# A change to a kernel

A Trainium2 kernel in raw Bass. Each change is traced through the code before it is run; then its result is given, and at the end why.

## The inputs

From the reference program:

~~~python
kernel_name = 'mk_xattn_seq_d2_seqx_r4_78b9ad'
~~~

The reference program's inputs, by name, type and shape:

~~~text
x: float32 [16, 128, 512]
ctx_2048: float32 [16, 128, 512]
L0_xattn_ln1_w: float32 [512]
L0_xattn_ln1_b: float32 [512]
L0_xattn_ln2_w: float32 [512]
L0_xattn_ln2_b: float32 [512]
L0_xattn_maa_x: float32 [512]
L0_xattn_maa_w1: float32 [512, 160]
L0_xattn_maa_w2: float32 [5, 32, 512]
L0_xattn_maa_stack: float32 [5, 512]
L0_xattn_time_decay: float32 [512]
L0_xattn_decay_w1: float32 [512, 64]
L0_xattn_decay_w2: float32 [64, 512]
L0_xattn_faaaa: float32 [32, 16]
L0_xattn_Wr: float32 [512, 512]
L0_xattn_Wk: float32 [512, 512]
L0_xattn_Wv: float32 [512, 512]
L0_xattn_Wg: float32 [512, 512]
L0_xattn_Wo: float32 [512, 512]
L0_xattn_gn_w: float32 [512]
L0_xattn_gn_b: float32 [512]
L0_xattn_ffn_maa_k: float32 [512]
L0_xattn_ffn_maa_r: float32 [512]
L0_xattn_ffn_Wk: float32 [512, 512]
L0_xattn_ffn_Wr: float32 [512, 512]
L0_xattn_ffn_Wv: float32 [512, 512]
L1_xattn_ln1_scale: float32 [512]
L1_xattn_ln1_offset: float32 [512]
L1_xattn_wq1: float32 [512, 2048]
L1_xattn_bq1: float32 [2048]
L1_xattn_wk1: float32 [512, 2048]
L1_xattn_bk1: float32 [2048]
L1_xattn_wv1: float32 [512, 2048]
L1_xattn_bv1: float32 [2048]
L1_xattn_wo1: float32 [2048, 512]
L1_xattn_bo1: float32 [512]
L1_xattn_bias_k1: float32 [1, 1, 16, 128]
L1_xattn_bias_v1: float32 [1, 1, 16, 128]
L1_xattn_ln2_scale: float32 [512]
L1_xattn_ln2_offset: float32 [512]
L1_xattn_wq2: float32 [512, 2048]
L1_xattn_bq2: float32 [2048]
L1_xattn_wk2: float32 [512, 2048]
L1_xattn_bk2: float32 [2048]
L1_xattn_wv2: float32 [512, 2048]
L1_xattn_bv2: float32 [2048]
L1_xattn_wo2: float32 [2048, 512]
L1_xattn_bo2: float32 [512]
L1_xattn_bias_k2: float32 [1, 1, 16, 128]
L1_xattn_bias_v2: float32 [1, 1, 16, 128]
L1_xattn_ln_mlp_scale: float32 [512]
L1_xattn_ln_mlp_offset: float32 [512]
L1_xattn_w_fc1: float32 [512, 2048]
L1_xattn_b_fc1: float32 [2048]
L1_xattn_w_fc2: float32 [2048, 512]
L1_xattn_b_fc2: float32 [512]
~~~

## The kernel

This version passes the check below. Parts that the changes do not touch are left out, as marked.

~~~python
import math
from contextlib import ExitStack
import numpy as np
import concourse.bass as bass
from concourse import mybir
ALU = mybir.AluOpType
ACT = mybir.ActivationFunctionType
AX = mybir.AxisListType.X
F32 = mybir.dt.float32
FR = mybir.dt.float32r
P = 128
B, L, E = 16, 128, 512
EC = E // P
NQ = B // 4
QT = 4 * L
# ... lines 16 to 45 left out
def layernorm_dve(v, x4, xn4, stats, mv, std, rstd, bn_done, stats_ready, std_ready, xn0_ready, n, link):
# ... lines 47 to 49 left out
    for b in range(4):
        v.tensor_scalar(xn4[:, b, :], x4[:, b, :], mv[:, b, 0:1], rstd[:, b:b + 1], ALU.subtract,
                        ALU.mult).then_inc(xn0_ready, 1)
def time_mix(nc, io, x2):
    J = 6
    MIX = [None, 1, 3, 0, 2, 4]
    STEPS = 32
    with ExitStack() as ctx:
# ... lines 58 to 94 left out
        xf = sb("xf", [P, EC, QT])
        x_hi = sb("x_hi", [P, EC, QT], FR)
        x_lo = sb("x_lo", [P, EC, QT], FR)
# ... lines 98 to 118 left out
        xf_ready, hi_ready, split_ready, x_used = sem("xf_ready"), sem("hi_ready"), sem("split_ready"), sem("x_used")
# ... lines 120 to 123 left out
        v_hi_ready, v_split_ready = sem("v_hi_ready"), sem("v_split_ready")
        ruk_ready, bonus_full, bonus_used = sem("ruk_ready"), sem("bonus_full"), sem("bonus_used")
        vb_full, s0_set, scanned = sem("vb_full"), sem("s0_set"), sem("scanned")
        rs_ready, rs_used, att_ready = sem("rs_ready"), sem("rs_used"), sem("att_ready")
        g_full, g_ready = sem("g_full"), sem("g_ready")
        cent_full, cent_out, var_full, gstd_ready = sem("cent_full"), sem("cent_out"), sem("var_full"), sem("gstd_ready")
        grstd_ready, unpacked = sem("grstd_ready"), sem("unpacked")
        y_ready, y_hi_ready, y_split_ready, wo_full = sem("y_ready"), sem("y_hi_ready"), sem("y_split_ready"), sem("wo_full")
        def flat(tile):
            return tile[:, :, :, :].rearrange("p a b c -> p (a b c)")[:, 0:4 * QT].rearrange("p (a b) -> p a b", a=4)
        def quad3(ap):
            return ap.rearrange("p (b t) -> p b t", b=4)
        state = [flat(xn)[:, 0:2, :], flat(xn)[:, 2:4, :]]
        prod = [xf[:, 0:2, :], xf[:, 2:4, :], sx[:, 0:2, :], sx[:, 2:4, :]]
        y_hi = kk_fr[:, :, :, 1:L + 1]
        y_lo = vv_fr[:, :, :, 1:L + 1]
        dh = h5[0:64, :]
        h4 = ew[0:LORA, :]
        xnT = [pj[0], pj[1], mx[0], mx[1]]
        raw_lora1 = sx[:, 0:2, :].rearrange("p a b -> p (a b)")[:, 0:640].rearrange("p (c m) -> p c m", c=EC)
        raw_dec1 = sx[:, 2, 0:256].rearrange("p (c m) -> p c m", c=EC)
        raw_spread = flat(kk).rearrange("p a b -> p (a b)")
        raw_lora2 = wd[:].rearrange("p c b t -> p c (b t)")[0:96, :, :]
        FIRST = (("vec", vec), ("ident", ident), ("prev1", prev))
        CONSTS = (("head_sum", head_sum), ("centre", centre), ("head_mean4", head_mean4), ("unpack", unpack), ("pick_k", pick_k), ("dec2", dec2))
        N_CONST = 16 * (len(CONSTS) + 1)
        block = ctx.enter_context(nc.Block())
        def x_used_wait(engine, q, j, c):
            if c < EC - 1:
                engine.wait_ge(x_used, q * 15 + (j * 3 + c + 1))
            elif j == 0:
                engine.wait_ge(lora_full, q * 3 + 2)
            elif j == 1:
                engine.wait_ge(lora_full, q * 3 + 3)
            else:
                engine.wait_ge(f_full, q * 12 + (j - 1) * 4)
        def quads(engine, quad):
            quad(0, True, False)
            with engine.Fori(1, NQ - 1) as q:
                quad(q, False, False)
            quad(NQ - 1, False, True)
        @block.sync
        def _(sp):
            def load_x(q, b):
                sp.dma_start(xq[:, b, :], io["x"][bass.ds(q * 4 + b, 1)].rearrange("a t e -> (a t) e")).then_inc(x_in[b // 3], 16)
            for b in range(4):
                load_x(0, b)
            for name, tile in FIRST:
                sp.dma_start(tile[:], io[name]).then_inc(first_in, 16)
            sp.dma_start(raw_lora1, io["lora1"]).then_inc(first_in, 16)
            sp.dma_start(raw_dec1, io["dec1"]).then_inc(first_in, 16)
            sp.dma_start(rr[:], io["l0w"][0]).then_inc(rr_in, 16)
            sp.dma_start(lora2[:], io["lora2"][0:P, :]).then_inc(const_in, 16)
            sp.dma_start(raw_lora2, io["lora2r"]).then_inc(spread_in, 16)
            sp.dma_start(gg[:], io["l0w"][1]).then_inc(gg_in, 16)
            for name, tile in CONSTS:
                sp.dma_start(tile[:], io[name]).then_inc(const_in, 16)
            sp.dma_start(raw_spread, io["spread_v"]).then_inc(spread_in, 16)
            def quad(q, first, last):
                sp.dma_start(s0[:], io["s0"][bass.ds(q, 1)].rearrange("a p c d b -> (a p) c d b")).then_inc(quad_in, 16)
                if first:
                    for j in range(2, 5):
                        sp.wait_ge(w_ready, 3 + j)
                        sp.dma_start(gg[:], io["l0w"][j]).then_inc(gg_in, 16)
                if not last:
                    for b in range(4):
                        sp.wait_ge(vb_full, q * STEPS + 8 * (b + 1))
                        load_x(q + 1, b)
                sp.wait_ge(rs_used, q * STEPS + STEPS)
                sp.dma_start(rr[:], io["x"][bass.ds(q * 4, 4)].rearrange("b t e -> t b e")).then_inc(quad_in, 16)
                sp.wait_ge(res_added, q * 4 + 4)
                sp.dma_start(x2[bass.ds(q * 4, 4)].rearrange("b t e -> t b e"), rr[:]).then_inc(x2_out, 16)
            quads(sp, quad)
            sp.wait_ge(x2_out, NQ * 16 + 16)
        @block.gpsimd
        def _(gp):
            gp.memset(eps[:], EPS).then_inc(ready, 1)
            gp.memset(rest[:], 0.0).then_inc(x2_out, 16)
            def pack(s, m):
                hi, lo = (h5_split[32 * m:32 * m + 32, 0, :], h5_split[32 * m:32 * m + 32, 1, :]) if m < 4 else (
# ... lines 204 to 212 stand in the diff
                    pack(s, MIX[s + 2])
# ... lines 214 to 219 stand in the diff
                gp.memset(kk[:, :, :, 0:1], 1.0).then_inc(pad_ready, 1)
                for t in range(STEPS):
                    if t in (2, 3):
                        gp.wait_ge(bonus_full, q * 4 + (2 * t - 2))
                    if t >= 4:
                        gp.wait_ge(rs_used, q * STEPS + (t - 3))
                    gp.wait_ge(scanned, q * (3 * STEPS) + 3 * (t + 1))
                    g = t // 8
                    gp.tensor_tensor(prod[t % 4], state[t % 2], rr[:, g:g + 1, :].broadcast_to([P, 2, QT]), ALU.mult).then_inc(rs_ready, 1)
        @block.scalar
        def _(act):
            def split_w(j):
                if j == 0:
                    act.wait_ge(rr_in, 16)
                    raw = rr
                else:
                    act.wait_ge(gg_in, j * 16)
                    raw = gg
                act.activation(w_hi[:, j], raw[:], ACT.Copy).then_inc(w_hi_ready, 1)
            def roots(q):
                act.wait_ge(stats_ready, q + 1)
                act.activation(std[:, :], mv[:, :, 1], ACT.Sqrt, bias=eps[:]).then_inc(std_ready, 1)
            def quad(q, first, last):
                def hi(j, c):
                    act.wait_ge(xf_ready, q * (4 * J) + (4 * j + c + 1))
                    if j > 0:
                        x_used_wait(act, q, j - 1, c)
                    elif not first:
                        act.wait_ge(g_full, q * 4)
                    act.activation(x_hi[:, c, :], xf[:, c, :], ACT.Copy).then_inc(hi_ready, 1)
                def decay(f):
                    act.wait_ge(decay_full, q * 4 + (f + 1))
                    if first and f == 0:
                        act.wait_ge(ready, 2)
                    if f > 0:
                        act.wait_ge(decay_out, q * 8 + 2 * f)
                    else:
                        act.wait_ge(hl_lo, q * 2 + 2)
                    col = VEC["time_decay"] + f
                    act.activation(ew[:], pj[(1 + f) % 2][:], ACT.Exp, bias=vec[:, col:col + 1]).then_inc(decay_out, 1)
                    act.wait_ge(decay_out, q * 8 + (2 * f + 1))
                    act.activation(wd[:, f, :, 1:L], quad3(ew[:])[:, :, 0:L - 1], ACT.Exp, scale=-1.0).then_inc(decay_out, 1)
                def evacuate(j, f):
                    act.wait_ge(f_full, q * 12 + ((j - 2) * 4 + f + 1))
                    if j == 2:
                        if f == 0:
                            act.wait_ge(pack_in[0], q * 48 + 48)
                            act.wait_ge(pack_in[1], q * 144 + 144)
                        ins = act.activation(rr[:, f, :], vb[:, f, :], ACT.Copy)
                    elif j == 3:
                        ins = act.activation(kk[:, f, :, 1:L + 1], quad3(vb[:, f, :]), ACT.Copy)
                    else:
                        ins = act.activation(vv[:, f, :, 1:L + 1], quad3(vb[:, f, :]), ACT.Copy)
                    ins.then_inc(f_free, 1)
                def value_hi(c):
                    act.wait_ge(f_free, q * 12 + (8 + c + 1))
                    act.activation(quad3(v_hi[:, c, :]), vv[:, c, :, 0:L], ACT.Copy).then_inc(v_hi_ready, 1)
                def normalised(c):
                    act.wait_ge(xnT_full, q * 4 + (c + 1))
                    act.activation(xn[:, c, :, 1:L + 1], quad3(xnT[c][:]), ACT.Identity,
                                   bias=vec[:, VEC["ln1_b"] + c:VEC["ln1_b"] + c + 1],
                                   scale=vec[:, VEC["ln1_w"] + c:VEC["ln1_w"] + c + 1]).then_inc(xn_ready, 1)
                def gate(f):
                    act.wait_ge(g_full, q * 4 + (f + 1))
                    act.activation(gg[:, f, :], pj[1][:], ACT.Silu).then_inc(g_ready, 1)
                def square(f):
                    act.wait_ge(cent_full, q * 4 + (f + 1))
                    act.activation(ew[:], mx[f % 2][:], ACT.Square).then_inc(cent_out, 1)
                    w = VEC["gn_w"] + f
                    act.activation(vv[:, f, :, 1:L + 1], quad3(mx[f % 2][:]), ACT.Identity, scale=vec[:, w:w + 1]).then_inc(cent_out, 1)
                def deviation(f):
                    act.wait_ge(var_full, q * 4 + (f + 1))
                    act.activation(grs[:], pj[0][:, 0:P], ACT.Sqrt, bias=eps[:]).then_inc(gstd_ready, 1)
                def gated_hi(f):
                    act.wait_ge(y_ready, q * 8 + (2 * f + 2))
                    act.activation(y_hi[:, f], vv[:, f, :, 1:L + 1], ACT.Copy).then_inc(y_hi_ready, 1)
                normalised(0)
                normalised(1)
                hi(0, 0)
                normalised(2)
                hi(0, 1)
                normalised(3)
                hi(0, 2)
                hi(0, 3)
# ... lines 304 to 317 left out
                if first:
                    split_w(1)
                    act.wait_ge(spread_in, 32)
                    act.activation(spread_v[:].rearrange("p a b -> p (a b)"), raw_spread, ACT.Copy).then_inc(w_hi_ready, 1)
                for c in range(3):
                    hi(2, c)
                act.wait_ge(lora_full, q * 3 + 3)
                act.wait_ge(hl_lo, q * 2 + 1)
                act.activation(dh, pj[0][0:64, :], ACT.Tanh).then_inc(lora_out, 1)
                hi(2, 3)
                if first:
                    split_w(2)
                for j in range(2, 5):
                    for c in range(3):
                        hi(j + 1, c)
                        if j == 2:
                            decay(c)
                    for f in range(EC):
                        evacuate(j, f)
                        if j == 4 and f == 0:
                            act.wait_ge(pad_ready, q * 2 + 1)
                            value_hi(0)
                    hi(j + 1, 3)
                    if j == 2:
                        decay(3)
                    if first and j < 4:
                        split_w(j + 1)
                for c in range(1, EC):
                    value_hi(c)
                act.wait_ge(quad_in, q * 32 + 16)
                for t in range(STEPS):
                    act.wait_ge(vb_full, q * STEPS + (t + 1))
                    d = 2 * (t % 8)
                    act.activation(vb[:, 2 * (t % 2):2 * (t % 2) + 2, 0:QT:L], s0[:, t // 8, d:d + 2, :], ACT.Copy).then_inc(s0_set, 1)
                    for f in range(3):
                        if t == 8 * f + 11:
                            gate(f)
                        if t == 8 * f + 12:
                            square(f)
                        if t == 8 * f + 14:
                            deviation(f)
                        if t == 8 * f + 17:
                            gated_hi(f)
                gated_hi(2)
                gate(3)
                square(3)
                if not last:
                    roots(q + 1)
                deviation(3)
                gated_hi(3)
            act.wait_ge(first_in, 16 * (len(FIRST) + 2))
            act.activation(lora1[0][:], raw_lora1, ACT.Copy).then_inc(w_hi_ready, 1)
            act.activation(dec1[0][:], raw_dec1, ACT.Copy).then_inc(w_hi_ready, 1)
            act.wait_ge(ready, 1)
            roots(0)
            split_w(0)
            act.wait_ge(first_in, 16 * (len(FIRST) + 2))
            quads(act, quad)
        @block.vector
        def _(v):
            def split_w(j):
                v.wait_ge(w_hi_ready, (3, 5, 7, 8, 9)[j])
                v.tensor_tensor(w_lo[:, j], (gg if j else rr)[:], w_hi[:, j], ALU.subtract).then_inc(w_ready, 1)
            def norm_stats(q, b):
                if b == 0:
                    v.wait_ge(x_in[0], q * 48 + 48)
                elif b == 3:
                    v.wait_ge(x_in[1], q * 16 + 16)
                v.bn_stats(stats[:, b, :], xq[:, b, :]).then_inc(ln_step, 1)
            def norm_aggregate(q):
                v.wait_ge(ln_step, q * 5 + 4)
                v.memset(rstd[:, :], 1.0)
                for b in range(4):
                    ins = v.bn_aggr(mv[:, b, :], stats[:, b, :])
                ins.then_inc(stats_ready, 1)
            def norm_apply(q):
                v.wait_ge(std_ready, q + 1)
                v.reciprocal(rstd[:, :], std[:, :]).then_inc(ln_step, 1)
                v.wait_ge(ln_step, q * 5 + 5)
                for b in range(4):
# ... lines 398 to 406 stand in the diff
                def bonus(c):
                    v.wait_ge(bonus_full, q * 4 + (c + 1))
                    v.wait_ge(v_split_ready, q * 4 + (c + 1))
                    v.tensor_tensor(vv[:, c, :, 1:L + 1], quad3((pj[0], pj[1], mx[1], pj[0])[c][:]), vv[:, c, :, 1:L + 1],
                                    ALU.mult).then_inc(bonus_used, 1)
                def add_bonus(f):
                    v.wait_ge(rs_used, q * STEPS + 8 * (f + 1))
                    v.wait_ge(bonus_used, q * 4 + (f + 1))
                    v.tensor_tensor(vv[:, f, :, 1:L + 1], quad3(mx[f % 2][:]), vv[:, f, :, 1:L + 1], ALU.add).then_inc(att_ready, 1)
                def inverse(f):
                    v.wait_ge(gstd_ready, q * 4 + (f + 1))
                    v.reciprocal(grs[:], grs[:]).then_inc(grstd_ready, 1)
                def gated(f):
                    v.wait_ge(unpacked, q * 4 + (f + 1))
                    v.wait_ge(cent_out, q * 8 + (2 * f + 2))
                    v.tensor_tensor(vv[:, f, :, 1:L + 1], vv[:, f, :, 1:L + 1], quad3(pj[0][:]), ALU.mult).then_inc(y_ready, 1)
                    b_ = VEC["gn_b"] + f
                    v.wait_ge(g_ready, q * 4 + (f + 1))
                    v.wait_ge(y_ready, q * 8 + (2 * f + 1))
                    v.scalar_tensor_tensor(out=vv[:, f, :, 1:L + 1], in0=vv[:, f, :, 1:L + 1], scalar=vec[:, b_:b_ + 1],
                                           in1=quad3(gg[:, f, :]), op0=ALU.add, op1=ALU.mult).then_inc(y_ready, 1)
                def gated_lo(f):
                    v.wait_ge(y_hi_ready, q * 4 + (f + 1))
                    v.tensor_tensor(y_lo[:, f], vv[:, f, :, 1:L + 1], y_hi[:, f], ALU.subtract).then_inc(y_split_ready, 1)
                v.tensor_copy(xn[:, :, :, 0], prev[:, :, bass.ds(q * 4, 4)]).then_inc(sx_ready, 1)
                v.wait_ge(sx_ready, q * 5 + 1)
                for c in range(EC):
                    v.wait_ge(xn_ready, q * 4 + (c + 1))
                    v.tensor_tensor(quad3(sx[:, c, :]), xn[:, c, :, 0:L], xn[:, c, :, 1:L + 1], ALU.subtract).then_inc(sx_ready, 1)
                    if c == 0:
                        v.wait_ge(xnT_full, q * 4 + 4)
                    m = VEC["maa_x"] + c
# ... lines 439 to 447 stand in the diff
                v.tensor_tensor(h5_split[0:LORA, 3, :], h4, h5_split[0:LORA, 2, :], ALU.subtract).then_inc(hl_lo, 1)
                if first:
                    v.wait_ge(w_hi_ready, 4)
                    v.tensor_tensor(lora2p[32:64], raw_lora2[32:64], lora2p[32:64], ALU.subtract).then_inc(w_ready, 1)
                for j in range(1, J):
                    for c in range(EC):
                        s = VEC["stack%d" % MIX[j]] + c
                        n = (j - 1) * 4 + c
                        v.wait_ge(split_ready, q * (4 * J) + (4 * (j - 1) + c + 1))
# ... lines 457 to 468 stand in the diff
                for c in range(EC):
                    u = VEC["faaaa"] + c
# ... lines 471 to 477 stand in the diff
                    g = t // 8
                    pair = vb[:, 2 * (t % 2):2 * (t % 2) + 2, :]
                    pair4 = pair.rearrange("p d (b t) -> p d b t", b=4)
                    v.wait_ge(s0_set, q * STEPS + (t + 1))
                    v.tensor_tensor(pair4, pair4, kk[:, g:g + 1, :, 0:L].broadcast_to([P, 2, 4, L]), ALU.mult).then_inc(scanned, 1)
                    if t >= 2:
                        v.wait_ge(rs_ready, q * STEPS + (t - 1))
                    v.wait_ge(scanned, q * (3 * STEPS) + (3 * t + 1))
                    for d in range(2):
                        v.tensor_tensor_scan(state[t % 2][:, d, :], wd[:, g].rearrange("p b t -> p (b t)"), pair[:, d, :], 0.0,
                                             ALU.mult, ALU.add).then_inc(scanned, 1)
                    if t == 0:
                        bonus(0)
                    if 1 <= t <= 3:
                        value_lo(t)
                    if t in (2, 3):
                        bonus(t - 1)
                    if t == 5:
                        bonus(3)
                    for f in range(3):
                        if t == 8 * f + 10:
                            add_bonus(f)
                        if t == 8 * f + 14:
                            inverse(f)
                        if t == 8 * f + 15:
                            gated(f)
                        if t == 8 * f + 17:
                            gated_lo(f)
                if not last:
                    for b in range(3):
                        norm_stats(q + 1, b)
                gated_lo(2)
                add_bonus(3)
                if not last:
                    norm_stats(q + 1, 3)
                    norm_aggregate(q + 1)
                inverse(3)
                gated(3)
                gated_lo(3)
                if not last:
                    norm_apply(q + 1)
                v.wait_ge(quad_in, q * 32 + 32)
                for b in range(4):
                    v.wait_ge(wo_full, q * 4 + (b + 1))
                    v.tensor_tensor(rr[:, b, :], rr[:, b, :], vb[:, b, :], ALU.add).then_inc(res_added, 1)
            v.memset(std[:], 1.0)
            for b in range(4):
                norm_stats(0, b)
            norm_aggregate(0)
            v.wait_ge(w_hi_ready, 2)
            v.tensor_tensor(lora1[1][:], raw_lora1, lora1[0][:], ALU.subtract).then_inc(w_ready, 1)
            v.tensor_tensor(dec1[1][:], raw_dec1, dec1[0][:], ALU.subtract).then_inc(w_ready, 1)
            norm_apply(0)
            split_w(0)
            v.wait_ge(first_in, 16 * (len(FIRST) + 2))
            v.wait_ge(w_ready, 3)
            quads(v, quad)
        @block.tensor
        def _(pe):
            def quad(q, first, last):
                def mix(j, c):
                    if j >= J:
                        return
                    n = (j - 1) * 4 + c
                    if n >= 2:
                        pe.wait_ge(mx_free, q * 20 + (n - 1))
                    if j == 1:
                        lhs, rhs = lora2[32:64, c * P:(c + 1) * P], h5[32:64, :]
                    else:
                        if c == 0 and j == 2:
                            pe.wait_ge(pack_in[0], q * 48 + 48)
                        elif c == 0:
                            pe.wait_ge(pack_in[1], q * 144 + 144)
                        lhs, rhs = lora2p[:, j - 2, c * P:(c + 1) * P], packed[:, j - 2, :]
                    pe.matmul(mx[n % 2][:], lhs, rhs, start=True, stop=True).then_inc(mx_full, 1)
                def stage(j, c):
                    start, last_c = c == 0, c == EC - 1
                    if first and start:
                        pe.wait_ge(w_ready, (2, 2, 3, 5, 6)[j])
                    pe.wait_ge(split_ready, q * (4 * J) + (4 * j + c + 1))
                    x = (x_hi[:, c, :], x_lo[:, c, :])
# ... lines 559 to 617 left out
                def gate(f, half):
                    if half == 0:
                        if f == 0:
                            pe.wait_ge(bonus_used, q * 4 + 2)
                            pe.wait_ge(split_ready, q * (4 * J) + 4 * J)
# ... lines 623 to 626 left out
                    for c in (2 * half, 2 * half + 1):
                        ins = mm3(pe, pj[1][:], [t[:, 3, c, f * P:(f + 1) * P] for t in (w_hi, w_lo)], (x_hi[:, c, :], x_lo[:, c, :]),
# ... lines 629 to 655 left out
                for b in range(4):
                    pe.wait_ge(xn0_ready, q * 4 + (b + 1))
                    for c in range(EC):
                        ins = pe.transpose(xnT[c][:, b * P:(b + 1) * P], xf[:, b, c * P:(c + 1) * P], ident[:])
# ... lines 660 to 732 left out
def channel_mix(nc, io, x2, x3):
    with ExitStack() as ctx:
# ... lines 735 to 756 left out
        xf = [sb("xk", [P, EC, QT]), sb("xr", [P, EC, QT])]
        x_hi = [sb("xk_hi", [P, EC, QT], FR), sb("xr_hi", [P, EC, QT], FR)]
        x_lo = [sb("xk_lo", [P, EC, QT], FR), sb("xr_lo", [P, EC, QT], FR)]
# ... lines 760 to 770 left out
        sx_ready, xf_ready, hi_ready, split_ready = sem("sx_ready"), sem("xf_ready"), sem("hi_ready"), sem("split_ready")
# ... lines 772 to 796 left out
        def _(gp):
            gp.memset(eps[:], EPS).then_inc(ready, 1)
            gp.memset(rest[:], 0.0).then_inc(x3_out, 16)
        @block.scalar
        def _(act):
# ... lines 802 to 813 left out
            def mix_hi(q, j):
                for c in range(EC):
                    act.wait_ge(xf_ready, q * 8 + (4 * j + c + 1))
                    act.activation(x_hi[j][:, c, :], xf[j][:, c, :], ACT.Copy).then_inc(hi_ready, 1)
            def square(q):
# ... lines 819 to 821 left out
                for c in range(EC):
                    act.wait_ge(k2_ready, q * 4 + (c + 1))
                    act.activation(k2_hi[:, c, :], xf[0][:, c, :], ACT.Copy).then_inc(k2_hi_ready, 1)
# ... lines 825 to 848 left out
        def _(v):
            def split_w(j):
                v.wait_ge(w_hi_ready, j + 1)
                v.tensor_tensor(w_lo[:, j], raw[j][:], w_hi[:, j], ALU.subtract).then_inc(w_ready, 1)
# ... lines 853 to 860 left out
            def shift(q):
                v.tensor_copy(xn[:, :, :, 0], prev[:, :, bass.ds(q * 4, 4)]).then_inc(prev_ready, 1)
                v.wait_ge(prev_ready, q + 1)
                for c in range(EC):
                    v.wait_ge(xn_ready, q * 4 + (c + 1))
                    v.tensor_tensor(sx[:, c, :].rearrange("p (b t) -> p b t", b=4), xn[:, c, :, 0:L],
                                    xn[:, c, :, 1:L + 1], ALU.subtract).then_inc(sx_ready, 1)
            def mix(q, j, name):
                for c in range(EC):
                    v.wait_ge(sx_ready, q * 4 + (c + 1))
                    m = VEC[name] + c
                    v.scalar_tensor_tensor(out=xf[j][:, c, :].rearrange("p (b t) -> p b t", b=4),
                                           in0=sx[:, c, :].rearrange("p (b t) -> p b t", b=4), scalar=vec[:, m:m + 1],
                                           in1=xn[:, c, :, 1:L + 1], op0=ALU.mult, op1=ALU.add).then_inc(xf_ready, 1)
                for c in range(EC):
                    v.wait_ge(hi_ready, q * 8 + (4 * j + c + 1))
                    v.tensor_tensor(x_lo[j][:, c, :], xf[j][:, c, :], x_hi[j][:, c, :], ALU.subtract).then_inc(split_ready, 1)
            def square(q):
                for c in range(EC):
                    v.wait_ge(relu_ready, q * 4 + (c + 1))
                    v.tensor_tensor(xf[0][:, c, :], relu[:, c, :], relu[:, c, :], ALU.mult).then_inc(k2_ready, 1)
                for c in range(EC):
                    v.wait_ge(k2_hi_ready, q * 4 + (c + 1))
                    v.tensor_tensor(k2_lo[:, c, :], xf[0][:, c, :], k2_hi[:, c, :], ALU.subtract).then_inc(k2_split_ready, 1)
# ... lines 885 to 913 left out
        def _(pe):
# ... lines 915 to 920 left out
            def keys(q, read=None):
                for f in range(EC):
                    if read is not None:
                        pe.wait_ge(gated, read + (f + 1))
                    for c in range(EC):
                        pe.wait_ge(split_ready, q * 8 + (c + 1))
                        ins = mm3(pe, mm[:, f, :], (w_hi[:, 0, c, f * P:(f + 1) * P], w_lo[:, 0, c, f * P:(f + 1) * P]),
                                  (x_hi[0][:, c, :], x_lo[0][:, c, :]), c == 0, c == EC - 1)
                    ins.then_inc(k_full, 1)
            def receptances(q):
                for b in range(4):
                    for c in range(EC):
                        pe.wait_ge(split_ready, q * 8 + (4 + c + 1))
                        ins = mm3(pe, tr[:, b, :], (x_hi[1][:, c, b * P:(b + 1) * P], x_lo[1][:, c, b * P:(b + 1) * P]),
# ... lines 935 to 958 left out
def cross_attend(nc, io, x3, out):
# ... lines 960 to 966 left out
    with ExitStack() as ctx:
# ... lines 968 to 1127 left out
        def _(gp):
            gp.memset(eps[:], EPS).then_inc(ready, 1)
            def value_bias(i):
                gp.wait_ge(dv_in, 16 * (i + 1))
                if i > 0:
                    gp.wait_ge(v_out, i * 4)
                gp.tensor_tensor(dv[:], bvr[:, 0, :], bvr[:, 1, :], ALU.subtract).then_inc(dv_ready, 1)
            def add_bo(h, st, quad):
                gp.wait_ge(xn0_ready, ((h * 3 + st) * 2 + quad) * 4 + 4)
                for b in range(quad * 4, quad * 4 + 4):
                    ins = gp.tensor_tensor(xres[h][:, b, :], xres[h][:, b, :], bo[:, st, :], ALU.add)
                ins.then_inc(bo_added, 1)
            value_bias(0)
            gp.wait_ge(bo_in, 16)
# ... lines 1142 to 1325 left out
        def _(v):
            def split_q(i, k):
                v.wait_ge(wq_hi, i * 2 + (k + 1))
                v.tensor_tensor(wq[1][:, :, k * P:(k + 1) * P], sq[:, :, k * P:(k + 1) * P], wq[0][:, :, k * P:(k + 1) * P],
                                ALU.subtract).then_inc(wq_split, 1)
            def split_one(w, raw, w_hi, w_split, i):
                v.wait_ge(w_hi, i + 1)
                v.tensor_tensor(w[1][:], raw[:], w[0][:], ALU.subtract).then_inc(w_split, 1)
            def value_out(C, i):
                v.wait_ge(v_full, C.n * 2 + (i + 1))
                v.wait_ge(dv_ready, C.wkv + 1)
                v.tensor_tensor(vT[C.quad][:, 2 * i:2 * i + 2, :], ps[:, BANK_O + i, :].rearrange("p (b m) -> p b m", b=2),
                                dv[:].rearrange("p (a m) -> p a m", a=1).broadcast_to([P, 2, 256]), ALU.subtract).then_inc(v_out, 1)
# ... lines 1339 to 1355 left out
            def context_lo(A, hd):
                v.wait_ge(ct_hi, A.n * 2 + (hd + 1))
                v.scalar_tensor_tensor(out=cT[hd][1][:], in0=ps[:, BANK_PV, :], scalar=head_col(A, "bias_v", hd),
                                       in1=cT[hd][0][:], op0=ALU.add, op1=ALU.subtract).then_inc(ct_split, 1)
# ... lines 1360 to 1366 left out
            def norm_apply(ln, h, quad):
# ... lines 1368 to 1372 left out
                for b in range(4):
                    v.tensor_scalar(lt[:, b, :], xres[h][:, quad * 4 + b, :], mv[:, b, 0:1], rstd[:, b:b + 1], ALU.subtract,
                                    ALU.mult).then_inc(xn0_ready, 1)
            def norm_lo(ln, st, quad, U):
# ... lines 1377 to 1380 left out
                for c in range(EC):
# ... lines 1382 to 1384 left out
                    v.tensor_tensor(h2[1][:, c, quad * QT:(quad + 1) * QT], lt[:, c, :], h2[0][:, c, quad * QT:(quad + 1) * QT],
                                    ALU.subtract).then_inc(h_split, 1)
            def ctx_lo(n):
                v.wait_ge(c_hi, n + 1)
                quad = n % 2
                v.tensor_tensor(c2[1][:, :, quad * QT:(quad + 1) * QT], xres[1][:, quad * 4:quad * 4 + 4, :],
                                c2[0][:, :, quad * QT:(quad + 1) * QT], ALU.subtract).then_inc(c_split, 1)
# ... lines 1392 to 1469 left out
            def gelu_lo(M, k):
                v.wait_ge(u_hi, M.m * 2 + (k + 1))
                v.tensor_tensor(M.u[k][1][:], gelu[:, k, :], M.u[k][0][:], ALU.subtract).then_inc(u_split, 1)
# ... lines 1473 to 1775 left out
~~~

## The check

Each version is built for the chip and then run in the instruction-level simulator with its race detector on. The run must end, and the outputs must be finite and agree with the reference within bounds. A version can fail by a data race, a semaphore race, a deadlock, NaN or inf, wrong values, a read of memory that it has not written, or a refusal by the build. The simulator fills memory that was never written with NaN and refuses most reads of bytes that still belong to an earlier tile.

## Change 1, to the kernel above

~~~diff
--- before.py
+++ after.py
@@ -204,9 +204,16 @@
                     h5_split[0:LORA, 2, :], h5_split[0:LORA, 3, :])
                 for k, part in enumerate((hi, hi, lo)):
                     gp.dma_start(packed[32 * k:32 * k + 32, s, :], part).then_inc(pack_in[min(s, 1)], 16)
+            def lo(q, j):
+                for c in range(EC):
+                    gp.wait_ge(hi_ready, q * (4 * J) + (4 * j + c + 1))
+                    gp.tensor_tensor(x_lo[:, c, :], xf[:, c, :], x_hi[:, c, :], ALU.subtract).then_inc(split_ready, 1)
+            lo(0, 0)
             gp.wait_ge(w_ready, 4)
             gp.memset(wd[:], 0.0).then_inc(ready, 1)
             for q in range(NQ):
+                if q > 0:
+                    lo(q, 0)
                 gp.wait_ge(hl_hi, q * 2 + 1)
                 gp.wait_ge(hl_lo, q * 2 + 1)
                 for s in range(3):
@@ -214,6 +221,8 @@
                 gp.wait_ge(hl_hi, q * 2 + 2)
                 gp.wait_ge(hl_lo, q * 2 + 2)
                 pack(3, MIX[5])
+                for j in range(1, J):
+                    lo(q, j)
                 gp.wait_ge(mx_full, q * 20 + 20)
                 gp.memset(vv[:, :, :, 0:1], 0.0).then_inc(pad_ready, 1)
                 gp.wait_ge(w_hi_ready, 6)
@@ -398,9 +407,6 @@
                     v.tensor_scalar(xf[:, b, :], xq[:, b, :], mv[:, b, 0:1], rstd[:, b:b + 1], ALU.subtract,
                                     ALU.mult).then_inc(xn0_ready, 1)
             def quad(q, first, last):
-                def lo(j, c):
-                    v.wait_ge(hi_ready, q * (4 * J) + (4 * j + c + 1))
-                    v.tensor_tensor(x_lo[:, c, :], xf[:, c, :], x_hi[:, c, :], ALU.subtract).then_inc(split_ready, 1)
                 def value_lo(c):
                     v.wait_ge(v_hi_ready, q * 4 + (c + 1))
                     v.tensor_tensor(quad3(v_lo[:, c, :]), vv[:, c, :, 0:L], quad3(v_hi[:, c, :]), ALU.subtract).then_inc(v_split_ready, 1)
@@ -439,9 +445,6 @@
                     v.wait_ge(sx_ready, q * 5 + (c + 2))
                     v.scalar_tensor_tensor(out=quad3(xf[:, c, :]), in0=quad3(sx[:, c, :]), scalar=vec[:, m:m + 1],
                                            in1=xn[:, c, :, 1:L + 1], op0=ALU.mult, op1=ALU.add).then_inc(xf_ready, 1)
-                    if c > 0:
-                        lo(0, c - 1)
-                lo(0, EC - 1)
                 v.wait_ge(hl_hi, q * 2 + 1)
                 v.tensor_tensor(h5_split[:, 1, :], h5[:], h5_split[:, 0, :], ALU.subtract).then_inc(hl_lo, 1)
                 v.wait_ge(hl_hi, q * 2 + 2)
@@ -457,12 +460,8 @@
                         v.wait_ge(mx_full, q * 20 + (n + 1))
                         v.scalar_tensor_tensor(out=xf[:, c, :], in0=mx[n % 2][:], scalar=vec[:, s:s + 1],
                                                in1=sx[:, c, :], op0=ALU.add, op1=ALU.mult).then_inc(mx_free, 1)
-                        if c > 0:
-                            lo(j, c - 1)
                         v.wait_ge(mx_free, q * 20 + (n + 1))
                         v.tensor_tensor(quad3(xf[:, c, :]), quad3(xf[:, c, :]), xn[:, c, :, 1:L + 1], ALU.add).then_inc(xf_ready, 1)
-                    if j < J - 1:
-                        lo(j, EC - 1)
                     if first and j < J - 1:
                         split_w(j)
                 v.wait_ge(f_free, q * 12 + 8)
@@ -471,7 +470,6 @@
                     v.scalar_tensor_tensor(out=quad3(sx[:, c, :]), in0=quad3(rr[:, c, :]), scalar=vec[:, u:u + 1],
                                            in1=kk[:, c, :, 1:L + 1], op0=ALU.mult, op1=ALU.mult).then_inc(ruk_ready, 1)
                 value_lo(0)
-                lo(J - 1, EC - 1)
                 v.wait_ge(pad_ready, q * 2 + 2)
                 v.wait_ge(decay_out, q * 8 + 8)
                 for t in range(STEPS):
~~~

### Trace

1. The hunks, in order.
- Hunk 1: GpSimd gains `lo(q, j)`, which waits on `hi_ready`, reads `xf` and `x_hi`, writes `x_lo` and increments `split_ready`. `lo(0, 0)` stands before `gp.wait_ge(w_ready, 4)`, and `lo(q, 0)` opens each later trip.
- Hunk 2: after `pack(3, MIX[5])`, GpSimd runs `lo(q, j)` for j = 1..5, ahead of the `mx_full` wait and the `vv` pad memset (`pad_ready`).
- Hunk 3: VectorE loses its `lo` definition.
- Hunk 4: VectorE loses the stage 0 `lo` calls.
- Hunk 5: VectorE loses the `lo(j, ...)` calls of stages 1 to 5.
- Hunk 6: VectorE loses `lo(J - 1, EC - 1)` before the scan.

2. Operands of the moved instruction. `xf`, `x_hi` and `x_lo` are all allocated with `sb(...)`. The Trainium skill says GpSimd cannot touch PSUM, and no PSUM operand appears here. `x_hi` and `x_lo` are `FR`, a 4-byte form. GpSimd already issues a `tensor_tensor` from SBUF to SBUF for `prod`. The operand memories are legal.

3. With the `lo` calls gone, can VectorE overwrite `xf` while it is still being read? For j = 1, c = 0, q = 0, VectorE first meets `v.wait_ge(split_ready, q * (4 * J) + (4 * (j - 1) + c + 1))`, value 1. That is the completion of `lo(0, 0)` for c = 0, which itself waited for `hi_ready` 1, so both readers of `xf[:, 0, :]` are finished. For j = 3, c = 2 the value is 4*2+3 = 11, which is stage 2, chunk 2. For j = 5, c = 3 it is 20, which is stage 4, chunk 3. Increments come from one engine in chunk order, and each chunk has its own increment. The overwrite is ordered.

4. Can `x_lo` be overwritten while TensorE reads it? `hi(j, c)` on ScalarE runs `x_used_wait(act, q, j - 1, c)` for j > 0 before its write of `x_hi`, and `lo` follows through `hi_ready`. For j = 1, c = 0 this is `x_used` at 1. For c = 3, j = 1 it is `lora_full` at 2. The consumer count that protects `x_hi` therefore stands in front of `x_lo` as well. This closes by the same chain.

5. First trip, start of GpSimd. `eps` and `rest` are set, then `lo(0, 0)` waits for `hi_ready` 1..4. ScalarE reaches `hi(0, 0)` to `hi(0, 3)` after `normalised` and `xf_ready`, with no printed wait there on anything GpSimd does later. Its `roots(0)` has `ready` at 1 from the `eps` memset, which comes before `lo`. VectorE writes `xf` for stage 0 and increments `xf_ready` with no wait on `split_ready`. So `split_ready` reaches 4.

6. Does `w_ready` 4 then arrive? VectorE gives three before `quads` (`lora1`, `dec1`, `split_w(0)`), and the fourth after `hl_lo` and `w_hi_ready` 4. These need the stage 0 products, which need `split_ready` 4, already given. GpSimd then clears `wd`, giving `ready` 2.

7. Do the packs come out in time? `hl_hi` 2 must come before any stage 1 `xf`, because VectorE runs `v.wait_ge(hl_hi, q * 2 + 2)` ahead of `for j in range(1, J)`. Hence GpSimd passes `hl_hi` 2 and `hl_lo` 2 without any `hi(1, c)`. Stage 1 mixing uses `lora2` and `h5`; `packed` is needed from j = 2, and all packs are issued before `lo(0, 1)`. No cycle arises here.

8. The loop `for j in range(1, J)` with J = 6 runs j = 1..5. Its `hi_ready` thresholds at q = 0 are 5..8, 9..12, 13..16, 17..20 and 21..24. The last wait, for j = 5, c = 3, is 4*5+3+1 = 24. Only after that wait does GpSimd go on to `gp.wait_ge(mx_full, q * 20 + 20)` and `gp.memset(vv[:, :, :, 0:1], 0.0).then_inc(pad_ready, 1)`.

9. Which ScalarE instruction gives `hi_ready` its 24th increment, and what stands before it? In ScalarE's `for j in range(2, 5)`, trip j = 2 issues `hi(3, 0..2)`, the evacuations and `hi(3, 3)`, reaching 16. Trip j = 3 reaches 20. Trip j = 4 issues `hi(5, 0)`, `hi(5, 1)` and `hi(5, 2)`, reaching 23. It then runs `evacuate(4, 0)` and, at `if j == 4 and f == 0:`, `act.wait_ge(pad_ready, q * 2 + 1)`, which is 1 at q = 0. `hi(j + 1, 3)`, that is `hi(5, 3)`, is issued only after the f loop.

10. Could `pad_ready` reach 1 by another route? The printed increments are the `vv` memset and the `kk` memset, both on GpSimd and both after the new loop. VectorE's `v.wait_ge(pad_ready, q * 2 + 2)` agrees with two per trip. So `pad_ready` is 0 while GpSimd waits for `hi_ready` 24, and `hi_ready` is 23 while ScalarE waits for `pad_ready` 1. Each engine takes its own stream in order; neither can pass its wait.

11. Did the removed arrangement have this cycle? There, `lo(J - 1, EC - 1)` ran on VectorE after `value_lo(0)`, while GpSimd was free to clear the pad after `mx_full` 20. `mx_full` 20 needs `mx_free` 19 and the mixing, and neither needs `hi(5, 3)`. The cycle is new with hunk 2.

12. Can anything fail sooner in trip q = 0? Steps 3 and 4 order the new accesses, and `lo` writes no other buffer. Stages 1 to 4 proceed: `lo(0, 4)` gives `split_ready` 20 and stage 4 feeds `f_full` 9 for `evacuate(4, 0)`. ScalarE can thus get as far as its `pad_ready` wait, and any earlier stop would also be a hang. The later trips are never reached.

13. Weighing: buffer ordering holds through `split_ready` and `hi_ready`. The fault is the circular wait of steps 8 to 10, present on every schedule in the first trip. The forecast is a deadlock between GpSimd at `hi_ready` 24 and ScalarE at `pad_ready` 1.

Verdict before the run: it deadlocks (chance of passing: 2 in 100).

### Result

The version deadlocked.

~~~text
DeadlockException: Deadlock detected!
simulate(): machine quiescent with 11 timeline(s) still parked — deadlock:
  Core 0: PL waits for ACT, ACT waits for PL.
  The program has branches, so an instruction said to be still to come may never run.
  Core 0: PL is stuck at I-240 (TensorTensor, kernel.py:210): tm_hi_ready (Sem122) is 23 and must be >= 24. ACT I-985 (Activation, kernel.py:258) would add 1, but comes 6 instructions after I-975, where ACT is stuck; 48 more instructions would add to it.
  Core 0: ACT is stuck at I-975 (EventSemaphore, just before kernel.py:285): tm_pad_ready (Sem113) is 0 and must be >= 1. PL I-242 (Memset, kernel.py:227) would add 1, but comes 1 instruction after I-240, where PL is stuck; 7 more instructions would add to it.
  Core 0: PE is stuck at I-3698 (EventSemaphore, just before kernel.py:602): tm_v_split_ready (Sem138) is 0 and must be >= 1. DVE I-1998 (TensorTensor, kernel.py:412) would add 1, but DVE is stuck at it; 11 more instructions would add to it.
  Core 0: SP is stuck at I-86 (DMA
~~~

## Trying a fix

Steps 8 to 10 found it: `tm_hi_ready` 23 of 24 is GpSimd in `lo(0, 5)`, chunk 3; `tm_pad_ready` 0 of 1 is ScalarE before `value_hi(0)`. The repair must put both pad memsets between chunks 2 and 3. The message is cut in SP's line.

~~~diff
--- before.py
+++ after.py
@@ -205,6 +205,6 @@
                 for k, part in enumerate((hi, hi, lo)):
                     gp.dma_start(packed[32 * k:32 * k + 32, s, :], part).then_inc(pack_in[min(s, 1)], 16)
-            def lo(q, j):
-                for c in range(EC):
+            def lo(q, j, chunks=range(EC)):
+                for c in chunks:
                     gp.wait_ge(hi_ready, q * (4 * J) + (4 * j + c + 1))
                     gp.tensor_tensor(x_lo[:, c, :], xf[:, c, :], x_hi[:, c, :], ALU.subtract).then_inc(split_ready, 1)
@@ -222,10 +222,13 @@
                 gp.wait_ge(hl_lo, q * 2 + 2)
                 pack(3, MIX[5])
-                for j in range(1, J):
+                for j in range(1, J - 1):
                     lo(q, j)
+                lo(q, J - 1, range(EC - 1))
                 gp.wait_ge(mx_full, q * 20 + 20)
                 gp.memset(vv[:, :, :, 0:1], 0.0).then_inc(pad_ready, 1)
                 gp.wait_ge(w_hi_ready, 6)
                 gp.memset(kk[:, :, :, 0:1], 1.0).then_inc(pad_ready, 1)
+                lo(q, J - 1, (EC - 1,))
+                gp.wait_ge(split_ready, q * (4 * J) + 4 * J)
                 for t in range(STEPS):
                     if t in (2, 3):
~~~

GpSimd now needs only `hi_ready` 23 before the pads, the count the failed run reached. `hi(5, 3)` follows `pad_ready` 1 and needs nothing from the scan. The counts stay 24 and 2 per trip. The `split_ready` wait keeps `prod`, which reuses `xf`, behind the reads of `lo`. Remaining risks are aliases or TensorE waits in left-out lines, and a race in the scan or in later trips that the deadlock hid; these look small. Chance of passing: 86 in 100.

The patched version passed the check.

The pass confirms that the patched order ends the circular wait and agrees with the reference; it was not run on a chip. The patch cures the fault and keeps every `lo` on GpSimd. "must put both pad memsets between chunks 2 and 3" is too strong: only the `vv` memset has to precede chunk 3, and by the printed waits both could precede chunk 0. No run shows whether the added `split_ready` wait is needed, since it was not tested alone. No other printed place needs mending.

## Why change 1 failed

The rule comes from the code: two in-order streams deadlock when each waits for an increment that stands behind the other's wait and nothing else supplies either one. Before the change VectorE ran the last `lo`, so GpSimd's pad memsets stood behind no `hi_ready` wait.

A chip would hang too: the Trainium skill on hangs lists unsatisfiable semaphore waits as a cause. This was not run.

The trace in hindsight. The real cause was reached; steps 8 to 10 decided it, and the message confirmed them. Step 11 is false in "`mx_full` 20 needs `mx_free` 19": with n = 19, `pe.wait_ge(mx_free, q * 20 + (n - 1))` asks for 18. Its conclusion stands.

Step 12's "Steps 3 and 4 order the new accesses" claims more than it shows: those steps test two overwrites, `xf` by VectorE and `x_lo`, and no GpSimd `prod` write into `xf` after `lo`. The hang comes first, so no run shows that pair in the failing version; the patched version puts a `split_ready` wait between them.

Steps 4 and 6 rest partly on left-out TensorE lines. The stop at 23 settles that stages 0 to 4 proceed.

To carry over. When waits and work move to an engine that also issues another engine's release, list what the moved block now delays, and check that no increment it waits for stands behind a wait for that release.
